# A change to a kernel

A Trainium2 kernel in raw Bass. Each change is traced through the code before it is run; then its result is given, and at the end why.

## The inputs

From the reference program:

~~~python
kernel_name = 'mk_conv_preact_d2_conv_nhwc768_r4_8ce5f4'
~~~

The reference program's inputs, by name, type and shape:

~~~text
x: float32 [1, 16, 16, 192]
L0_conv_w_qkv: float32 [576, 192]
L0_conv_b_qkv: float32 [576]
L0_conv_w_pool_q: float32 [3, 3, 1, 16]
L0_conv_w_pool_k: float32 [3, 3, 1, 16]
L0_conv_w_pool_v: float32 [3, 3, 1, 16]
L0_conv_g_q: float32 [16]
L0_conv_b_q: float32 [16]
L0_conv_g_k: float32 [16]
L0_conv_b_k: float32 [16]
L0_conv_g_v: float32 [16]
L0_conv_b_v: float32 [16]
L0_conv_rel_pos_h: float32 [127, 16]
L0_conv_rel_pos_w: float32 [127, 16]
L0_conv_w_proj: float32 [192, 192]
L0_conv_b_proj: float32 [192]
L1_conv_qkv_w: float32 [192, 576]
L1_conv_qkv_b: float32 [576]
L1_conv_FacTu_w: float32 [192, 16]
L1_conv_q_facts_w: float32 [16, 16]
L1_conv_v_facts_w: float32 [16, 16]
L1_conv_FacTv_w: float32 [16, 192]
L1_conv_rel_pos_h: float32 [95, 16]
L1_conv_rel_pos_w: float32 [95, 16]
L1_conv_proj_w: float32 [192, 192]
L1_conv_proj_b: float32 [192]
~~~

## The kernel

This version passes the check below. Parts that the changes do not touch are left out, as marked.

~~~python
from contextlib import ExitStack
import concourse.bass as bass
from concourse import mybir
F32 = mybir.dt.float32
F32R = mybir.dt.float32r
ALU = mybir.AluOpType
ACT = mybir.ActivationFunctionType
AXX = mybir.AxisListType.X
SIDE = 16
TOK = SIDE * SIDE
DIM = 192
HEADS = 12
HD = DIM // HEADS
HALF = DIM // 2
GROUP = 6
QT = TOK // 128
HG = HEADS // 4
REL = 2 * SIDE - 1
PADDED = SIDE + 2
TAPS = 9
EPS = 1e-5
T0, T1, T2, C, E = range(5)
STAGE_TILES = (T0, T1, T2)
FIRST = {T0: 0, T1: 128, T2: 256, C: 2 * DIM, E: 2 * DIM + 128}
ROWS = {T0: 128, T1: 128, T2: 128, C: 128, E: 64}
PE_TAPS = {T0: range(0, 3), T1: range(0, 5), C: (), T2: (), E: ()}
DVE_TAPS = {T0: range(3, 9), T1: range(5, 9), C: range(0, 5), T2: range(0, 6)}
POOL_TAPS = {C: range(5, 9), T2: range(6, 9), E: range(0, 9)}
MATRICES = 5
ID0, CEN0, AVG0, SUM0 = 0, 128, 256, 384
NCST = SUM0 + 128
TAP0 = 0
BQKV0, LNG0, LNB0 = 45, 50, 55
BQKV1 = 60
MASK = 63
GRP0 = 65
NVEC = GRP0 + HALF
def q_place(h):
    return STAGE_TILES[h // 4], h % 4
def k_place(h):
    return STAGE_TILES[h // 4], 4 + h % 4
def attention_blocks(nc, x_t, w_qkv0, w_qkv1, consts, hots, vectors, neg_hot, rel, lora, biases, v_bias1, w_proj, w_proj_q, out_t):
    with ExitStack() as ctx:
        def sb(name, shape, dt=F32):
            return ctx.enter_context(nc.sbuf_tensor(name, shape, dt))
        def sem(name):
            return ctx.enter_context(nc.semaphore(name))
        def sems(name):
            return [sem(f"{name}_{b}") for b in range(2)]
# ... lines 50 to 61 left out
        vec = sb("vec", [128, NVEC])
# ... lines 63 to 71 left out
        lo_t = sb("lo_t", [16, 2, DIM])
        vb1 = sb("vb1", [128, DIM])
        wp = sb("wp", [128, 2, HG, DIM])
        wpq = sb("wpq", [128, 2, DIM])
        taps_m = sb("taps_m", [128, MATRICES, 128])
        pick = sb("pick", [128, 4, 8, 64], F32R)
        warm = sb("warm", [128, 128], mybir.dt.bfloat16)
        pad = sb("pad", [128, 5, PADDED, PADDED])
        conv = sb("conv", [128, 4, TOK])
        conv_p = sb("conv_p", [128, 3, TOK])
        tap_p = sb("tap_p", [128, 2, TOK])
        cen_e = sb("cen_e", [64, TOK])
        sq = sb("sq", [128, 5, TOK])
        lnl = sb("lnl", [128, 5, TOK])
        rstd = sb("rstd", [128, 5, TOK])
        nrm = sb("nrm", [128, 5, TOK])
        full = sb("full", [128, 2, TOK])
        qf = sb("qf", [128, 2, TOK])
        hi = sb("hi", [128, 3, TOK], F32R)
# ... lines 91 to 102 left out
        bank = [ctx.enter_context(nc.psum_tensor(f"bank{i}", [128, 512], F32)) for i in range(8)]
        ring = [bank[6], bank[0], bank[1], bank[4]]
        key_banks = bank[2:4]
        mt_ps = bank[2][0:4, 0:TOK]
        y_ps = [bank[7][0:HALF, 0:TOK], bank[6][0:HALF, 0:TOK]]
        o_ps = [bank[5][:, 0:TOK], bank[5][:, 0:TOK], bank[1][:, 0:TOK]]
        sum_ps = [bank[5][:, 0:TOK], bank[5][:, 0:TOK], bank[0][:, 0:TOK]]
        qkv_ps = {T0: bank[0][:, 0:TOK], C: bank[2][:, 0:TOK], T1: bank[1][:, 0:TOK], T2: bank[3][:, 0:TOK],
                  E: bank[7][:, TOK:2 * TOK]}
        qkv1_ps = {T0: bank[3][:, 0:TOK], T1: bank[2][:, 0:TOK], T2: bank[5][:, 0:TOK]}
        cen_ps = {t: bank[i][:, 0:TOK] for t, i in ((T0, 0), (T1, 5), (C, 2), (T2, 7), (E, 5))}
        var_ps = {T0: bank[1][:, 0:TOK], T1: bank[3][:, 0:TOK], C: bank[3][:, 0:TOK], T2: bank[7][:, TOK:2 * TOK],
                  E: bank[5][:, 0:TOK]}
        turn_ps, group_ps, v_ps = bank[5], bank[4][0:HALF], bank[7]
        ident = cst[:, ID0:ID0 + 128]
        centre = cst[:, CEN0:CEN0 + 128]
        average = cst[:, AVG0:AVG0 + 128]
        group_avg = vec[0:HALF, GRP0:GRP0 + HALF]
        sum_sel = cst[:, SUM0:SUM0 + 128]
        d_w0, d_cst, d_vec, d_w1 = map(sem, ("d_w0", "d_cst", "d_vec", "d_w1"))
        d_x = [sem("d_x_0"), sem("d_x_1")]
        d_nhot, d_rel, d_lora, d_vb, d_wp, d_wpq = map(sem, ("d_nhot", "d_rel", "d_lora", "d_vb", "d_wp", "d_wpq"))
# ... lines 125 to 136 left out
        taps_a = sem("taps_a")
# ... lines 138 to 143 left out
        lora_c = sem("lora_c")
        lora_w = sem("lora_w")
        w1_set = sem("w1_set")
        padded = sem("padded")
        conv_step = {t: sem(f"conv_step_{n}") for t, n in ((T0, "t0"), (T1, "t1"), (C, "c"), (T2, "t2"))}
        p_tap = sem("p_tap")
        p_sum = sem("p_sum")
# ... lines 151 to 156 left out
        scaled = sem("scaled")
# ... lines 158 to 181 left out
        normed = sems("normed")
        y_done = sems("y_done")
        x_set = sem("x_set")
        out_ready = sems("out_ready")
        order0 = [T0, C, T1, T2, E]
        cen_order = [T0, T1, C, T2, E]
        n_cen = {t: i + 1 for i, t in enumerate(cen_order)}
        n_padded = {t: i + 1 for i, t in enumerate(order0)}
        conv_slot = {T0: 0, T1: 1, C: 2, T2: 3}
        pool_order = [C, T2, E]
        def pool_sums(t):
            return sum(len(POOL_TAPS[u]) for u in pool_order[:pool_order.index(t) + 1])
        def unit_rel_dst(g, r):
            return qs[0:64, 4 * g:4 * g + 4, 128 * r:128 * r + 128]
        def ring_bank(g, n):
            return ring[n % 4]
        def unit_rel_src(g, r):
            return ring_bank(g, 2 + r)[0:64, :].rearrange("p (n h) -> p h n", h=4)
        lora_ps = bank[7][0:HALF, 0:2 * DIM].rearrange("p (t n) -> p t n", t=2)
        block = ctx.enter_context(nc.Block())
        @block.sync
        def _(sp):
            sp.dma_start(xs[0][0:HALF, 0], x_t[0:HALF]).then_inc(d_x[0], 16)
            sp.dma_start(w0[:, :, 0:2 * DIM], w_qkv0.rearrange("(t p) n -> p t n", p=HALF)[:, :, 0:2 * DIM]).then_inc(d_w0, 16)
            sp.dma_start(w0[:, :, 2 * DIM:], w_qkv0.rearrange("(t p) n -> p t n", p=HALF)[:, :, 2 * DIM:]).then_inc(d_w0, 16)
            sp.dma_start(relt[64:128, :, :], rel).then_inc(d_rel, 16)
            sp.dma_start(w1[:], w_qkv1.rearrange("(t p) n -> p t n", p=HALF)).then_inc(d_w1, 16)
            sp.dma_start(vb1[:], v_bias1).then_inc(d_vb, 16)
            sp.dma_start(add_w[HALF:HALF + 1].rearrange("p b t n -> p (b t n)"), biases).then_inc(d_bias, 16)
            for t in range(2):
                sp.wait_ge(out_ready[t], 1)
                sp.dma_start(out_t[t * HALF:(t + 1) * HALF, :], xs[2][0:HALF, t, :]).then_inc(d_out, 16)
            sp.wait_ge(d_out, 32)
        @block.gpsimd
        def _(pool):
            pool.memset(warm[:], 0.0).then_inc(warm_set, 1)
            pool.memset(pad[:], 0.0).then_inc(zeroed, 1)
            pool.memset(rel_w[:, 0::2, :, 0:32].bitcast(F32), 0.0).then_inc(rel_zeroed, 1)
            pool.memset(pick[:].bitcast(F32), 0.0).then_inc(zeroed, 1)
            pool.memset(ones[:], 1.0)
            pool.memset(va[:], 0.0).then_inc(zeroed, 1)
            pool.wait_ge(zeroed, 3)
            pool.memset(va[:, :, :, HD:HD + 1], 1.0).then_inc(ones_set, 1)
            pool.wait_ge(xn_set[0], 2)
            pool.dma_start(ks[0:64], hots.rearrange("p (h n) -> p h n", h=HEADS)).then_inc(d_hot, 16)
            pool.wait_ge(ones_set, 1)
            pool.wait_ge(rel_split, 1)
            def windows(b):
                for k in (2 * b, 2 * b + 1):
                    row = relt_s[64:128, k, 0:1]
                    src = bass.AP(row.tensor, row.offset, [list(row.ap[0]), [1, SIDE], [1, SIDE]])
                    first = 32 if k % 2 == 0 else 0
                    for c in (first, first + 16):
                        pool.tensor_copy(rel_w[64:128, k, :, c:c + 16], src).then_inc(rel_set, 1)
            windows(0)
            def convolve_pool(t):
                r, s = ROWS[t], pool_order.index(t)
                acc = conv_p[0:r, s, :]
                sums_before = pool_sums(t) - len(POOL_TAPS[t])
                taps_before = sums_before - s
                pool.wait_ge(padded, n_padded[t])
                if s >= 1:
                    pool.wait_ge(p_sum, sums_before)
                for i, k in enumerate(POOL_TAPS[t]):
                    src = pad[0:r, t, k // 3:k // 3 + SIDE, k % 3:k % 3 + SIDE]
                    w = vec[0:r, TAP0 + 9 * t + k:TAP0 + 9 * t + k + 1]
                    if i == 0:
                        pool.tensor_scalar(acc.rearrange("p (a c) -> p a c", a=SIDE), src, w, None, ALU.mult).then_inc(p_sum, 1)
                    else:
                        if i >= 3:
                            pool.wait_ge(p_sum, sums_before + i - 1)
                        tap = tap_p[0:r, i % 2, :]
                        pool.tensor_scalar(tap.rearrange("p (a c) -> p a c", a=SIDE), src, w, None, ALU.mult).then_inc(p_tap, 1)
                        pool.wait_ge(p_tap, taps_before + i)
                        pool.wait_ge(p_sum, sums_before + i)
                        pool.tensor_tensor(acc, acc, tap, ALU.add).then_inc(p_sum, 1)
            pool.wait_ge(rel_set, 4)
            convolve_pool(C)
            pool.memset(mt[:].bitcast(F32), 0.0).then_inc(mt_zeroed, 1)
            pool.wait_ge(mt_zeroed, 1)
            convolve_pool(T2)
            pool.wait_ge(p_sum, pool_sums(T2))
            pool.wait_ge(d_cst, 16)
            ident_four = bass.AP(ident.tensor, ident.offset, [[ident.ap[0][0], HALF], [0, 4], [1, HALF]])
            pool.tensor_copy(add_w[0:HALF].rearrange("p b t n -> p (b t) n"),
                             ident_four).then_inc(add_set, 1)
            pool.wait_ge(add_set, 1)
            convolve_pool(E)
            pool.wait_ge(p_sum, pool_sums(E))
            windows(1)
        @block.scalar
        def _(act):
            act.preload_act_table_set("natural_log_exp_and_others")
            act.dma_start(xs[0][0:HALF, 1], x_t[HALF:]).then_inc(d_x[1], 16)
            act.dma_start(vec[:], vectors).then_inc(d_vec, 16)
            act.dma_start(cst[:], consts).then_inc(d_cst, 16)
            act.dma_start(lo_w[:], lora).then_inc(d_lora, 16)
            act.dma_start(nhot[:], neg_hot).then_inc(d_nhot, 16)
            act.dma_start(wp[:], w_proj).then_inc(d_wp, 16)
            act.dma_start(wpq[:], w_proj_q).then_inc(d_wpq, 16)
            def group_rstd(b):
                act.wait_ge(gn_var[b], 1)
                act.activation(glog[:], gvar[:], ACT.Ln).then_inc(gn_log[b], 1)
                act.wait_ge(gn_log[b], 1)
                act.activation(grstd[:], glog[:], ACT.Exp, scale=-0.5).then_inc(gn_rstd[b], 1)
            def tile_stats(t):
                r, n = ROWS[t], n_cen[t]
                act.wait_ge(centred, n)
                act.activation(sq[0:r, t, :], cen_ps[t][0:r], ACT.Square).then_inc(squared, 1)
            def tile_rstd(t):
                r, n = ROWS[t], n_cen[t]
                act.wait_ge(varied, n)
                act.activation(lnl[0:r, t, :], var_ps[t][0:r], ACT.Ln, bias=vec[0:r, MASK + 1:MASK + 2]).then_inc(logged, 1)
                act.wait_ge(logged, n)
                act.activation(rstd[0:r, t, :], lnl[0:r, t, :], ACT.Exp, scale=-0.5).then_inc(rstd_set, 1)
            def move(b, g, n):
                act.wait_ge(picked[b], 2 * g + n + 1)
                act.activation((qs, ks)[n][64:128, 4 * g:4 * g + 4:2, :],
                               ring_bank(g, n)[0:64, :].rearrange("p (h n) -> p h n", h=2), ACT.Copy).then_inc(moved_a[b], 1)
            def rel_high(b, g, r):
                act.wait_ge(rel_done[b], 2 * g + r + 1)
                act.activation(unit_rel_dst(g, r), unit_rel_src(g, r), ACT.Copy).then_inc(rel_h[b], 1)
            def copy_maxima(b, g):
                act.wait_ge(max_t[b], g + 1)
                if b == 0 and g == 0:
                    act.wait_ge(mt_zeroed, 1)
                act.activation(mt[0:4, g, :], mt_ps, ACT.Copy).then_inc(max_c[b], 1)
            def exponentials(b, h):
                act.wait_ge(keyed[b], h + 1)
                act.activation(pt[:, h, :, :], key_banks[h % 2][:, :].rearrange("p (k n) -> p k n", k=QT),
                               ACT.Exp).then_inc(exped[b], 1)
            def o_copy(b, g):
                act.wait_ge(weighed[b], g + 1)
                act.activation(os_[:, g, :], o_ps[g], ACT.Copy).then_inc(o_copied[b], 1)
            def group_tail(b, g):
                act.wait_ge(summed[b], g + 1)
                act.activation(slog[:, g, :], sum_ps[g], ACT.Ln).then_inc(s_logged[b], 1)
                act.wait_ge(s_logged[b], g + 1)
                act.activation(srec[:, g, :], slog[:, g, :], ACT.Exp, scale=-1.0).then_inc(s_rec[b], 1)
            def stage(b, s, between={}):
                g = s - 1
                move(b, s, 0)
                move(b, s, 1)
                if g >= 1:
                    group_tail(b, g - 1)
                if 0 in between:
                    between[0]()
                if g >= 0:
                    copy_maxima(b, g)
                rel_high(b, s, 0)
                if 4 in between:
                    between[4]()
                rel_high(b, s, 1)
                if 1 in between:
                    between[1]()
                if g >= 0:
                    exponentials(b, 4 * g)
                    exponentials(b, 4 * g + 1)
                if 2 in between:
                    between[2]()
                if g >= 0:
                    exponentials(b, 4 * g + 2)
                    exponentials(b, 4 * g + 3)
                if 3 in between:
                    between[3]()
                if g >= 0:
                    o_copy(b, g)
            def last_stage(b):
                copy_maxima(b, HG - 1)
                for j in range(4):
                    exponentials(b, 4 * (HG - 1) + j)
                group_tail(b, HG - 2)
                group_tail(b, HG - 1)
            def copy_lora():
                act.wait_ge(lora_t, 1)
                act.activation(lo_t[:], bank[7][0:16, 0:2 * DIM].rearrange("p (k n) -> p k n", k=2), ACT.Copy).then_inc(lora_c, 1)
            def set_picks():
                act.wait_ge(zeroed, 2)
                act.wait_ge(d_cst, 16)
                idv = ident.rearrange("p (i c) -> p i c", i=8)
                for v, blocks, scale in ((0, (0, 1), 1.0), (1, (2, 3), 1.0), (2, (0, 2), HD ** -0.5), (3, (1, 3), HD ** -0.5)):
                    for k in blocks:
                        act.activation(pick[:, v, :, 16 * k:16 * k + 16], idv, ACT.Copy, scale=scale).then_inc(picks_set, 1)
            def pad_tile(t):
                r = ROWS[t]
                act.wait_ge(projected[0], n_padded[t])
                act.wait_ge(d_vec, 16)
                act.activation(pad[0:r, t, 1:1 + SIDE, 1:1 + SIDE],
                               qkv_ps[t][0:r].rearrange("p (a c) -> p a c", a=SIDE), ACT.Identity,
                               bias=vec[0:r, BQKV0 + t:BQKV0 + t + 1]).then_inc(padded, 1)
            def tap_matrices(first):
                act.wait_ge(d_cst, 16)
                act.wait_ge(d_vec, 16)
                for k in range(first, MATRICES):
                    act.activation(taps_m[:, k, :], centre, ACT.Copy,
                                   scale=vec[:, TAP0 + k:TAP0 + k + 1]).then_inc(taps_a, 1)
            def high(t):
                act.wait_ge(scaled, n_cen[t])
                act.activation(hi[:, t, :], nrm[:, t, :], ACT.Identity,
                               bias=vec[:, LNB0 + t:LNB0 + t + 1]).then_inc(hi_set[0], 1)
            def residual(t):
                to = qf[0:64, 0] if t == T0 else qf[64:128, 0] if t == T1 else qf[0:64, 1]
                act.wait_ge(scaled, n_cen[t])
                act.activation(to, nrm[0:64, t, :], ACT.Identity, bias=vec[0:64, LNB0 + t:LNB0 + t + 1]).then_inc(qf_set, 1)
            def stats_e():
                tile_stats(E)
                act.activation(cen_e[:], cen_ps[E][0:64], ACT.Copy).then_inc(e_copied, 1)
            def v_to_tokens_e():
                act.wait_ge(v_turned, 2)
                act.wait_ge(ones_set, 1)
# ... lines 392 to 396 left out
            pad_tile(C)
            pad_tile(T1)
            set_picks()
            tile_stats(T0)
            tap_matrices(PE_TAPS[T0].stop)
            tile_rstd(T0)
            pad_tile(T2)
            high(T0)
            copy_lora()
            def k_stats():
                tile_rstd(T1)
            def after_first():
                high(T1)
                residual(T0)
                pad_tile(E)
            def c_in():
                tile_stats(C)
                tile_rstd(C)
            stage(0, 0, {0: lambda: tile_stats(T1), 4: k_stats, 1: after_first, 3: c_in})
            stage(0, 1, {0: lambda: residual(T1), 1: lambda: tile_stats(T2), 2: lambda: tile_rstd(T2), 3: lambda: high(T2)})
            stage(0, 2, {1: stats_e, 2: lambda: tile_rstd(E), 3: v_to_tokens_e})
            residual(T2)
            last_stage(0)
            for t in range(2):
                act.wait_ge(gn_stat[1], t + 1)
                act.activation(xs[1][0:HALF, t, :], y_ps[t], ACT.Copy).then_inc(x_set, 1)
            group_rstd(1)
            def high1(t):
                act.wait_ge(projected[1], t + 1)
                act.activation(hi[:, t, :], qkv1_ps[t], ACT.Identity,
                               bias=vec[:, BQKV1 + t:BQKV1 + t + 1]).then_inc(hi_set[1], 1)
            high1(T0)
            high1(T1)
# ... lines 430 to 436 left out
        def _(dve):
            def stream(b, t):
                return xs[0][0:HALF, t, :] if b == 0 else y_ps[t]
            def group_norm_in(b):
                for t in range(2):
                    if b == 0:
                        dve.wait_ge(d_x[t], 16)
                    if b == 1:
                        dve.wait_ge(y_done[0], t + 1)
                    dve.bn_stats(stats[:, t, :], stream(b, t)).then_inc(gn_stat[b], 1)
                for t in range(2):
                    dve.wait_ge(gn_stat[b], t + 1)
                    dve.bn_aggr(mom[:, t, :], stats[:, t, :]).then_inc(gn_mom[b], 1)
                dve.wait_ge(gn_mom[b], 2)
                dve.tensor_tensor(sums[:], mom[:, :, 0], mom[:, :, 0], ALU.mult).then_inc(gn_in[b], 1)
            def group_norm_out(b):
# ... lines 453 to 460 left out
                for t in range(2):
                    if b == 1:
                        dve.wait_ge(x_set, t + 1)
                    dve.tensor_scalar(xn[:, t, :], stream(b, t), gmean[:, t:t + 1], grstd[:, t:t + 1],
                                      ALU.subtract, ALU.mult).then_inc(xn_set[b], 1)
            def normalise(t):
                r, n = ROWS[t], n_cen[t]
                dve.wait_ge(rstd_set, n)
                dve.scalar_tensor_tensor(out=nrm[0:r, t, :], in0=cen_e[:] if t == E else cen_ps[t][0:r],
                                         scalar=vec[0:r, LNG0 + t:LNG0 + t + 1], in1=rstd[0:r, t, :],
                                         op0=ALU.mult, op1=ALU.mult).then_inc(scaled, 1)
            def value(t):
                r = ROWS[t]
                dve.wait_ge(scaled, n_cen[t])
                dve.tensor_scalar(full[0:r, (C, E).index(t), :], nrm[0:r, t, :], vec[0:r, LNB0 + t:LNB0 + t + 1], None,
                                  ALU.add).then_inc(full_set, 1)
            def move(b, g, n):
                dve.wait_ge(picked[b], 2 * g + n + 1)
                dve.tensor_copy((qs, ks)[n][64:128, 4 * g + 1:4 * g + 4:2, :],
                                ring_bank(g, n)[64:128, :].rearrange("p (h n) -> p h n", h=2)).then_inc(moved_d[b], 1)
# ... lines 481 to 485 left out
            def maximum(b, h):
                dve.wait_ge(scored[b], h + 1)
                dve.tensor_reduce(mx[:, h, :], ring_bank(h // 4, 4 + h % 4)[:, :].rearrange("p (q n) -> p q n", q=QT),
                                  AXX, ALU.max).then_inc(maxed[b], 1)
            def o_norm(b, g):
                dve.wait_ge(s_rec[b], g + 1)
                if g == HG - 1:
                    dve.wait_ge(weighed[b], g + 1)
                dve.tensor_tensor(on[:, g, :], o_ps[g] if g == HG - 1 else os_[:, g, :], srec[:, g, :],
                                  ALU.mult).then_inc(normed[b], 1)
            def stage(b, s, between={}):
                move(b, s, 0)
                if 0 in between:
                    between[0]()
                move(b, s, 1)
                if 1 in between:
                    between[1]()
                rel_low(b, s, 0)
                if 4 in between:
                    between[4]()
                rel_low(b, s, 1)
                if s >= 2:
                    o_norm(b, s - 2)
                if 2 in between:
                    between[2]()
                maximum(b, 4 * s)
                maximum(b, 4 * s + 1)
                if 3 in between:
                    between[3]()
                maximum(b, 4 * s + 2)
                maximum(b, 4 * s + 3)
# ... lines 517 to 520 left out
            dve.wait_ge(d_cst, 16)
            dve.wait_ge(d_vec, 16)
            for k in PE_TAPS[T0]:
                dve.tensor_scalar(taps_m[:, k, :], centre, vec[:, TAP0 + k:TAP0 + k + 1], None,
                                  ALU.mult).then_inc(taps_d, 1)
            def taps(t, first, last):
                dst = conv[:, conv_slot[t], :].rearrange("p (a c) -> p a c", a=SIDE)
                for i, k in list(enumerate(DVE_TAPS[t]))[first:last]:
                    src = pad[:, t, k // 3:k // 3 + SIDE, k % 3:k % 3 + SIDE]
                    w = vec[:, TAP0 + 9 * t + k:TAP0 + 9 * t + k + 1]
                    if i == 0:
                        dve.wait_ge(padded, n_padded[t])
                        dve.tensor_scalar(dst, src, w, None, ALU.mult).then_inc(conv_step[t], 1)
                    else:
                        dve.wait_ge(conv_step[t], i)
                        dve.scalar_tensor_tensor(out=dst, in0=src, scalar=w, in1=dst, op0=ALU.mult,
                                                 op1=ALU.add).then_inc(conv_step[t], 1)
# ... lines 538 to 541 left out
            dve.scalar_tensor_tensor(out=relt_s[64:128].rearrange("p a b -> p (a b)"),
# ... lines 543 to 545 left out
                                     op0=ALU.mult, op1=ALU.add).then_inc(rel_split, 1)
            def add_lora(k):
                dve.wait_ge(d_w1, 16)
                dve.wait_ge(lora_w, k + 1)
                if k == 0:
                    for_w = w1[:, :, 0:2 * DIM].rearrange("p t (s n) -> p t s n", s=HG)[:, :, :, 0:64]
                    dve.tensor_tensor(for_w, lora_ps.rearrange("p t (s n) -> p t s n", s=HG), for_w, ALU.add).then_inc(w1_set, 1)
                else:
                    for_w = w1[:, :, 2 * DIM:3 * DIM]
                    dve.tensor_tensor(for_w, lora_ps, for_w, ALU.add).then_inc(w1_set, 1)
            def low(t):
                dve.wait_ge(hi_set[0], t + 1)
                dve.scalar_tensor_tensor(out=lo[:, t, :], in0=nrm[:, t, :], scalar=vec[:, LNB0 + t:LNB0 + t + 1],
                                         in1=hi[:, t, :].bitcast(F32), op0=ALU.add, op1=ALU.subtract).then_inc(lo_set[0], 1)
            taps(T1, 0, 4)
            normalise(T0)
            dve.wait_ge(d_cst, 16)
            dve.tensor_copy(ident_r[:], ident).then_inc(id_set, 1)
            low(T0)
            taps(C, 0, 1)
            def v_to_tokens():
                dve.wait_ge(ones_set, 1)
                dve.wait_ge(v_turned, 1)
                dve.tensor_copy(va[:, :, 0:8, 0:HD],
                                turn_ps[:, 0:QT * HD * 8].rearrange("p (q h c) -> p q h c", q=QT, c=HD)).then_inc(v_set[0], 1)
            def t1_norm():
                normalise(T1)
            def t1_low():
                low(T1)
                taps(C, 3, 5)
            def masks():
                dve.wait_ge(d_nhot, 16)
                dve.tensor_copy(nhot_r[:], nhot[:].rearrange("p (j n) -> p j n", j=4)).then_inc(id_set, 1)
            def c_norm():
                normalise(C)
                value(C)
            def t2_in():
                v_to_tokens()
                low(T2)
            stage(0, 0, {1: lambda: taps(C, 1, 3), 4: t1_norm, 2: t1_low, 3: masks})
            taps(T2, 0, 3)
            c_norm()
            stage(0, 1, {0: lambda: taps(T2, 3, 5), 1: lambda: taps(T2, 5, 6), 2: lambda: normalise(T2), 3: t2_in})
            add_lora(0)
            stage(0, 2, {1: lambda: add_lora(1), 2: lambda: (normalise(E), value(E))})
            o_norm(0, HG - 2)
            o_norm(0, HG - 1)
            group_norm_in(1)
            group_norm_out(1)
            def low1(t):
                dve.wait_ge(hi_set[1], t + 1)
                dve.scalar_tensor_tensor(out=lo[:, t, :], in0=qkv1_ps[t],
                                         scalar=vec[:, BQKV1 + t:BQKV1 + t + 1],
                                         in1=hi[:, t, :].bitcast(F32), op0=ALU.add, op1=ALU.subtract).then_inc(lo_set[1], 1)
# ... lines 600 to 617 left out
        def _(pe):
            warm_row = warm[:, 0:1]
            warm_again = bass.AP(warm_row.tensor, warm_row.offset, [list(warm_row.ap[0]), [0, 4], [1, 128]])
            def warm_up(n, to=bank[6]):
                for _ in range(n):
                    pe.matmul(to[:, :], warm[:], warm_again, start=True, stop=True)
            def group_sums(b):
                pe.wait_ge(gn_in[b], 1)
                if b == 0:
                    pe.wait_ge(d_vec, 16)
                pe.matmul(group_ps[:, 0:4], group_avg, mom[:].rearrange("p t k -> p (t k)"), start=True, stop=False)
                pe.matmul(group_ps[:, 1:4:2], group_avg, sums[:], start=False, stop=True).then_inc(gn_sum[b], 1)
# ... lines 630 to 635 left out
                                   start=(k == 0), stop=(k == 1))
                    if k == 1:
                        mm.then_inc(projected[b], 1)
            def convolve(t, first, last):
                for k in PE_TAPS[t][first:last]:
                    if k == 0:
                        pe.wait_ge(padded, n_padded[t])
                    if t == T0:
                        pe.wait_ge(taps_d, k + 1)
                    if t == T1 and k == PE_TAPS[T0].stop:
                        pe.wait_ge(taps_a, MATRICES - PE_TAPS[T0].stop)
                    pe.matmul(cen_ps[t], taps_m[:, k, :], pad[:, t, k // 3:k // 3 + SIDE, k % 3:k % 3 + SIDE],
                              start=(k == 0), stop=False, skip_group_check=True)
            def centre_tile(t):
                r = ROWS[t]
                parts = []
                if t in DVE_TAPS:
                    pe.wait_ge(conv_step[t], len(DVE_TAPS[t]))
                    parts.append(conv[0:r, conv_slot[t], :])
                if t in POOL_TAPS:
                    pe.wait_ge(p_sum, pool_sums(t))
                    parts.append(conv_p[0:r, pool_order.index(t), :])
                if t == T2:
                    pe.wait_ge(lora_c, 1)
                if t == E:
                    pe.wait_ge(s_logged[0], 1)
                for n, part in enumerate(parts):
                    mm = pe.matmul(cen_ps[t][0:r], centre[0:r, 0:r], part, start=(n == 0 and not PE_TAPS[t]),
                                   stop=(n == len(parts) - 1), skip_group_check=True)
                mm.then_inc(centred, 1)
            def variance(t):
                r = ROWS[t]
                pe.wait_ge(squared, n_cen[t])
                if t == C:
                    pe.wait_ge(logged, n_cen[T1])
                if t == T2:
                    pe.wait_ge(padded, n_padded[E])
                if t == E:
                    pe.wait_ge(e_copied, 1)
                pe.matmul(var_ps[t][0:r, :], average[0:r, 0:r], sq[0:r, t, :], start=True, stop=True).then_inc(varied, 1)
            def turn(t):
                r, n = ROWS[t], (C, E).index(t)
                pe.wait_ge(full_set, n + 1)
                for q in range(QT):
                    mm = pe.transpose(turn_ps[:, q * r:(q + 1) * r], full[0:r, n, q * 128:(q + 1) * 128],
                                      ident[0:r, 0:r])
                mm.then_inc(v_turned, 1)
# ... lines 683 to 696 left out
            def pick_unit(b, g, n):
# ... lines 698 to 707 left out
                mm.then_inc(picked[b], 1)
            def rel_unit(b, g, r):
                if r == 0:
                    pe.wait_ge(moved_a[b], 2 * g + 1)
                    pe.wait_ge(moved_d[b], 2 * g + 1)
                    if g == 0:
                        pe.wait_ge(rel_set, 4 * b + 4)
                ring_free(b, g, 2 + r)
                heads = qs[64:128, 4 * g:4 * g + 4, :].rearrange("p h (y x) -> p x y h", x=SIDE)
                out = ring_bank(g, 2 + r)[0:64, :]
                by_x = out[0:32].rearrange("p (y x h) -> p x y h", y=8, x=SIDE)
                for i in range(8):
                    y = 8 * r + i
                    pe.matmul(out[:, 64 * i:64 * i + 64], rel_w[64:128, 2 * b, SIDE - 1 - y, 0:64],
                              heads[:, :, y, :], start=True, stop=False, skip_group_check=True)
                for x in range(SIDE):
                    mm = pe.matmul(by_x[:, x], rel_w[64:128, 2 * b + 1, SIDE - 1 - x, 0:32], heads[:, x, 8 * r:8 * r + 8, :],
                                   start=False, stop=True, skip_group_check=True)
                mm.then_inc(rel_done[b], 1)
            def score(b, h):
                g, n = h // 4, 4 + h % 4
                if h % 4 == 0:
                    pe.wait_ge(rel_l[b], 2 * g + 2)
                    pe.wait_ge(moved_a[b], 2 * g + 2)
                    pe.wait_ge(moved_d[b], 2 * g + 2)
                    pe.wait_ge(d_hot, 16)
                ring_free(b, g, n)
                for q in range(QT):
                    mm = pe.matmul(ring_bank(g, n)[:, q * TOK:(q + 1) * TOK], qs[:, h, q * 128:(q + 1) * 128], ks[:, h, :],
                                   start=True, stop=True)
                mm.then_inc(scored[b], 1)
            def turn_maxima(b, g):
                pe.wait_ge(maxed[b], 4 * g + 4)
                if b == 0 and g == 0:
                    pe.wait_ge(scaled, n_cen[C])
                    pe.wait_ge(id_set, 2)
                if g >= 1:
                    pe.wait_ge(exped[b], 4 * g - 1)
                for q in range(QT):
                    mm = pe.matmul(mt_ps[:, q * 128:(q + 1) * 128], mx[:, 4 * g:4 * g + 4, q], ident_r[:],
                                   start=True, stop=True)
                mm.then_inc(max_t[b], 1)
            def score_by_key(b, h):
                g, j = h // 4, h % 4
                if j == 0:
                    pe.wait_ge(max_c[b], g + 1)
                if b == 0 and h == 1:
                    pe.wait_ge(logged, n_cen[C])
                if h >= 2:
                    pe.wait_ge(exped[b], h - 1)
                for k in range(QT):
                    dst = key_banks[h % 2][:, k * TOK:(k + 1) * TOK]
                    pe.matmul(dst, ks[:, h, k * 128:(k + 1) * 128], qs[:, h, :], start=True, stop=False)
                    mm = pe.matmul(dst, nhot_r[:, j, :], mt[:, g, :], start=False, stop=True)
                mm.then_inc(keyed[b], 1)
            def weigh(b, g):
                pe.wait_ge(exped[b], 4 * g + 4)
                pe.wait_ge(v_set[b], 1 if b == 0 and g == 0 else 2)
                if b == 1 and g == 0:
                    pe.wait_ge(lo_set[1], 3)
                if g == 1:
                    pe.wait_ge(s_logged[b], 1)
                for k in range(QT):
                    for j in range(4):
                        mm = pe.matmul(o_ps[g][32 * j:32 * j + 32, :], va[:, k, 4 * g + j, :], pt[:, 4 * g + j, k, :],
                                       start=(k == 0), stop=(k == QT - 1), skip_group_check=True)
                mm.then_inc(weighed[b], 1)
            def spread_sums(b, g):
                pe.wait_ge(o_copied[b], g + 1)
                pe.matmul(sum_ps[g], sum_sel, os_[:, g, :], start=True, stop=True).then_inc(summed[b], 1)
            first_y = [[True, True], [True, True]]
            def onto_y(b, t, weights, moving, stop=False):
                mm = pe.matmul(y_ps[t], weights, moving, start=first_y[b][t], stop=stop, skip_group_check=True)
                first_y[b][t] = False
                return mm
            def out_project(b, g, t):
                pe.wait_ge(normed[b], g + 1)
                pe.wait_ge(d_wp, 16)
                mm = onto_y(b, t, wp[:, b, g, t * HALF:(t + 1) * HALF], on[:, g, :], stop=(g == HG - 1))
                if g == HG - 1:
                    mm.then_inc(y_done[b], 1)
            def q_project(t):
                pe.wait_ge(d_wpq, 16)
                pe.wait_ge(qf_set, 3)
                for k, r in enumerate((128, 64)):
                    onto_y(0, t, wpq[0:r, k, t * HALF:(t + 1) * HALF], qf[0:r, k, :])
# ... lines 794 to 801 left out
            def stage(b, s, between={}):
                g = s - 1
                pick_unit(b, s, 0)
                if 0 in between:
                    between[0]()
                pick_unit(b, s, 1)
                if g >= 1:
                    spread_sums(b, g - 1)
                if 1 in between:
                    between[1]()
                if g >= 0:
                    turn_maxima(b, g)
                rel_unit(b, s, 0)
                if 2 in between:
                    between[2]()
                rel_unit(b, s, 1)
                if 6 in between:
                    between[6]()
                if g >= 0:
                    score_by_key(b, 4 * g)
                    score_by_key(b, 4 * g + 1)
                if 3 in between:
                    between[3]()
                if g >= 0:
                    score_by_key(b, 4 * g + 2)
                    score_by_key(b, 4 * g + 3)
                if 4 in between:
                    between[4]()
                score(b, 4 * s)
                score(b, 4 * s + 1)
                score(b, 4 * s + 2)
                if 5 in between:
                    between[5]()
                score(b, 4 * s + 3)
                if g >= 1:
                    out_project(b, g - 1, 0)
                if g >= 0:
                    weigh(b, g)
            def add_input(b, t):
                if b == 0:
                    pe.wait_ge(add_set, 1)
                    pe.wait_ge(d_bias, 16)
                    pe.wait_ge(x_ones, 2)
                else:
                    pe.wait_ge(x_set, 2)
                    pe.wait_ge(v_set[1], 2)
                if t == 1:
                    pe.wait_ge(maxed[b], 4 * (HG - 1) + 1)
                onto_y(b, t, add_w[:, b, t, :], xs[b][:, t, :])
            def last_stage(b):
                g = HG - 1
                add_input(b, 1)
                out_project(b, 0, 1)
                turn_maxima(b, g)
                spread_sums(b, g - 1)
                score_by_key(b, 4 * g)
                score_by_key(b, 4 * g + 1)
                score_by_key(b, 4 * g + 2)
                score_by_key(b, 4 * g + 3)
                if b == 0:
                    q_project(1)
                direct_sums(b, g)
                weigh(b, g)
                out_project(b, 1, 0)
                out_project(b, 1, 1)
                out_project(b, 2, 0)
                out_project(b, 2, 1)
            def lora_first():
# ... lines 870 to 873 left out
                mm.then_inc(lora_t, 1)
            def lora_second(k):
                pe.wait_ge(lora_c, 1)
                if k == 0:
                    pe.wait_ge(scaled, n_cen[T2])
                else:
                    pe.wait_ge(w1_set, 1)
                for t in range(2):
                    mm = pe.matmul(lora_ps[:, t, :], lo_t[:, k, t * HALF:(t + 1) * HALF], lo_w[:, DIM:2 * DIM],
                                   start=True, stop=True)
                mm.then_inc(lora_w, 1)
# ... lines 885 to 896 left out
            project(0, T2, (1,))
            lora_first()
            convolve(T1, 0, 4)
            def project_e():
                pe.wait_ge(lora_c, 1)
                project(0, E)
            def t1_centre():
                convolve(T1, 4, 5)
                centre_tile(T1)
            def q_and_e():
                pe.wait_ge(w1_set, 2)
                centre_tile(E)
            def x_and_e():
                variance(E)
                add_input(0, 0)
            stage(0, 0, {1: t1_centre, 2: lambda: variance(T1), 4: project_e})
            centre_tile(C)
            stage(0, 1, {0: lambda: variance(C), 6: lambda: centre_tile(T2), 3: lambda: variance(T2), 4: lambda: turn(C)})
            stage(0, 2, {0: lambda: lora_second(0), 1: lambda: lora_second(1), 2: q_and_e, 3: x_and_e, 5: lambda: turn(E)})
            q_project(0)
            last_stage(0)
            warm_up(5, bank[2])
            group_sums(1)
            warm_up(5, bank[2])
            project(1, T0)
            project(1, T1)
            def project_rest():
                project(1, T2)
                warm_up(2, bank[2])
            def project_v(q):
                for k in range(2):
                    mm = pe.matmul(v_ps[:, q * DIM:(q + 1) * DIM], xn[:, k, q * 128:(q + 1) * 128],
                                   w1[:, k, 2 * DIM:3 * DIM], start=(k == 0), stop=(k == 1))
                if q == 1:
                    mm.then_inc(v_proj, 1)
            project_v(0)
            stage(1, 0, {0: lambda: project_v(1), 4: project_rest, 5: lambda: warm_up(1, bank[2])})
            stage(1, 1, {0: lambda: warm_up(2, bank[2]), 1: lambda: warm_up(3, bank[2]), 3: lambda: add_input(1, 0)})
            stage(1, 2)
            last_stage(1)
def shape_constants(np):
    cst = np.zeros((128, NCST), np.float32)
    r = np.arange(128)
    same = (r[:, None] // HD == r[None, :] // HD).astype(np.float32) / HD
    cst[:, ID0:ID0 + 128] = np.eye(128, dtype=np.float32)
    cst[:, CEN0:CEN0 + 128] = np.eye(128, dtype=np.float32) - same
    cst[:, AVG0:AVG0 + 128] = same
    c = np.arange(HALF)
    vec = np.zeros((128, NVEC), np.float32)
    vec[:HALF, GRP0:GRP0 + HALF] = (c[:, None] // GROUP == c[None, :] // GROUP) / np.float32(GROUP)
    cst[:, SUM0:SUM0 + 128] = r[:, None] == r[None, :] // 32 * 32 + HD
    t = np.arange(TOK)
    hots = np.zeros((64, TOK), np.float32)
    for k in range(SIDE):
        for b in range(2):
            hots[16 * b + k] = t % SIDE == k
            hots[32 + 16 * b + k] = t // SIDE == k
    hot = np.zeros((128, 4, 128), np.float32)
    for j in range(4):
        hot[j, j] = -1.0
    return cst, np.tile(hots, (1, HEADS)), hot.reshape(128, 512), vec
def kernel(**inputs):
# ... lines 959 to 962 left out
    cst, hots, hot, vec = shape_constants(np)
    heads_of = {T0: ("q", "k", 0), T1: ("q", "k", 4), T2: ("q", "k", 8), C: ("v", "v", 0), E: ("v", None, 8)}
    columns = []
    for t in (T0, T1, T2, C, E):
        for n, name in enumerate(heads_of[t][0:2]):
# ... lines 968 to 974 left out
            vec[rows, TAP0 + 9 * t:TAP0 + 9 * t + TAPS] = np.tile(taps.T, (4, 1))
            vec[rows, BQKV0 + t] = a["L0_conv_b_qkv"][col:col + 64]
            vec[rows, LNG0 + t] = np.tile(a[f"L0_conv_g_{name}"], 4)
            vec[rows, LNB0 + t] = np.tile(a[f"L0_conv_b_{name}"], 4)
# ... lines 979 to 983 left out
    for k, name in enumerate(("L0_conv_rel_pos_h", "L0_conv_rel_pos_w", "L1_conv_rel_pos_h", "L1_conv_rel_pos_w")):
        rel[:, k] = np.tile(a[name][REL - 1::-1].T, (4, 1))
# ... lines 986 to 1004 left out
    args = [nc.dram_tensor(k, v.shape, F32, kind="ExternalInput").ap() for k, v in arrays.items()]
    out = nc.dram_tensor("out_t", (DIM, TOK), F32, kind="ExternalOutput").ap()
# ... lines 1007 to 1011 left out
~~~

## The check

Each version is built for the chip and then run in the instruction-level simulator with its race detector on. The run must end, and the outputs must be finite and agree with the reference within bounds. A version can fail by a data race, a semaphore race, a deadlock, NaN or inf, wrong values, a read of memory that it has not written, or a refusal by the build. The simulator fills memory that was never written with NaN and refuses most reads of bytes that still belong to an earlier tile.

## Change 1, to the kernel above

~~~diff
--- before.py
+++ after.py
@@ -23,10 +23,10 @@
 STAGE_TILES = (T0, T1, T2)
 FIRST = {T0: 0, T1: 128, T2: 256, C: 2 * DIM, E: 2 * DIM + 128}
 ROWS = {T0: 128, T1: 128, T2: 128, C: 128, E: 64}
-PE_TAPS = {T0: range(0, 3), T1: range(0, 5), C: (), T2: (), E: ()}
-DVE_TAPS = {T0: range(3, 9), T1: range(5, 9), C: range(0, 5), T2: range(0, 6)}
-POOL_TAPS = {C: range(5, 9), T2: range(6, 9), E: range(0, 9)}
-MATRICES = 5
+PE_TAPS = {T0: range(0, 3), T1: range(0, 5), C: (), T2: range(0, 6), E: ()}
+DVE_TAPS = {T0: range(3, 9), T1: range(5, 9), C: range(0, 3), T2: range(6, 9)}
+POOL_TAPS = {C: range(3, 9), E: range(0, 9)}
+MATRICES = 6
 ID0, CEN0, AVG0, SUM0 = 0, 128, 256, 384
 NCST = SUM0 + 128
 TAP0 = 0
@@ -78,7 +78,7 @@
         warm = sb("warm", [128, 128], mybir.dt.bfloat16)
         pad = sb("pad", [128, 5, PADDED, PADDED])
         conv = sb("conv", [128, 4, TOK])
-        conv_p = sb("conv_p", [128, 3, TOK])
+        conv_p = sb("conv_p", [128, 2, TOK])
         tap_p = sb("tap_p", [128, 2, TOK])
         cen_e = sb("cen_e", [64, TOK])
         sq = sb("sq", [128, 5, TOK])
@@ -110,7 +110,7 @@
         qkv_ps = {T0: bank[0][:, 0:TOK], C: bank[2][:, 0:TOK], T1: bank[1][:, 0:TOK], T2: bank[3][:, 0:TOK],
                   E: bank[7][:, TOK:2 * TOK]}
         qkv1_ps = {T0: bank[3][:, 0:TOK], T1: bank[2][:, 0:TOK], T2: bank[5][:, 0:TOK]}
-        cen_ps = {t: bank[i][:, 0:TOK] for t, i in ((T0, 0), (T1, 5), (C, 2), (T2, 7), (E, 5))}
+        cen_ps = {t: bank[i][:, 0:TOK] for t, i in ((T0, 0), (T1, 5), (C, 5), (T2, 7), (E, 5))}
         var_ps = {T0: bank[1][:, 0:TOK], T1: bank[3][:, 0:TOK], C: bank[3][:, 0:TOK], T2: bank[7][:, TOK:2 * TOK],
                   E: bank[5][:, 0:TOK]}
         turn_ps, group_ps, v_ps = bank[5], bank[4][0:HALF], bank[7]
@@ -188,7 +188,7 @@
         n_cen = {t: i + 1 for i, t in enumerate(cen_order)}
         n_padded = {t: i + 1 for i, t in enumerate(order0)}
         conv_slot = {T0: 0, T1: 1, C: 2, T2: 3}
-        pool_order = [C, T2, E]
+        pool_order = [C, E]
         def pool_sums(t):
             return sum(len(POOL_TAPS[u]) for u in pool_order[:pool_order.index(t) + 1])
         def unit_rel_dst(g, r):
@@ -202,6 +202,7 @@
         @block.sync
         def _(sp):
             sp.dma_start(xs[0][0:HALF, 0], x_t[0:HALF]).then_inc(d_x[0], 16)
+            sp.dma_start(vec[:], vectors).then_inc(d_vec, 16)
             sp.dma_start(w0[:, :, 0:2 * DIM], w_qkv0.rearrange("(t p) n -> p t n", p=HALF)[:, :, 0:2 * DIM]).then_inc(d_w0, 16)
             sp.dma_start(w0[:, :, 2 * DIM:], w_qkv0.rearrange("(t p) n -> p t n", p=HALF)[:, :, 2 * DIM:]).then_inc(d_w0, 16)
             sp.dma_start(relt[64:128, :, :], rel).then_inc(d_rel, 16)
@@ -259,8 +260,6 @@
             convolve_pool(C)
             pool.memset(mt[:].bitcast(F32), 0.0).then_inc(mt_zeroed, 1)
             pool.wait_ge(mt_zeroed, 1)
-            convolve_pool(T2)
-            pool.wait_ge(p_sum, pool_sums(T2))
             pool.wait_ge(d_cst, 16)
             ident_four = bass.AP(ident.tensor, ident.offset, [[ident.ap[0][0], HALF], [0, 4], [1, HALF]])
             pool.tensor_copy(add_w[0:HALF].rearrange("p b t n -> p (b t) n"),
@@ -273,7 +272,6 @@
         def _(act):
             act.preload_act_table_set("natural_log_exp_and_others")
             act.dma_start(xs[0][0:HALF, 1], x_t[HALF:]).then_inc(d_x[1], 16)
-            act.dma_start(vec[:], vectors).then_inc(d_vec, 16)
             act.dma_start(cst[:], consts).then_inc(d_cst, 16)
             act.dma_start(lo_w[:], lora).then_inc(d_lora, 16)
             act.dma_start(nhot[:], neg_hot).then_inc(d_nhot, 16)
@@ -329,14 +327,12 @@
                 if g >= 0:
                     copy_maxima(b, g)
                 rel_high(b, s, 0)
-                if 4 in between:
-                    between[4]()
-                rel_high(b, s, 1)
                 if 1 in between:
                     between[1]()
                 if g >= 0:
                     exponentials(b, 4 * g)
                     exponentials(b, 4 * g + 1)
+                rel_high(b, s, 1)
                 if 2 in between:
                     between[2]()
                 if g >= 0:
@@ -346,6 +342,8 @@
                     between[3]()
                 if g >= 0:
                     o_copy(b, g)
+                if 4 in between:
+                    between[4]()
             def last_stage(b):
                 copy_maxima(b, HG - 1)
                 for j in range(4):
@@ -403,19 +401,19 @@
             pad_tile(T2)
             high(T0)
             copy_lora()
-            def k_stats():
-                tile_rstd(T1)
-            def after_first():
+            def first_done():
                 high(T1)
+                pad_tile(E)
                 residual(T0)
-                pad_tile(E)
             def c_in():
                 tile_stats(C)
                 tile_rstd(C)
-            stage(0, 0, {0: lambda: tile_stats(T1), 4: k_stats, 1: after_first, 3: c_in})
-            stage(0, 1, {0: lambda: residual(T1), 1: lambda: tile_stats(T2), 2: lambda: tile_rstd(T2), 3: lambda: high(T2)})
-            stage(0, 2, {1: stats_e, 2: lambda: tile_rstd(E), 3: v_to_tokens_e})
-            residual(T2)
+            def t2_in():
+                tile_rstd(T2)
+                high(T2)
+            stage(0, 0, {0: lambda: tile_stats(T1), 1: lambda: tile_rstd(T1), 2: first_done})
+            stage(0, 1, {0: c_in, 2: lambda: tile_stats(T2), 3: t2_in, 4: lambda: residual(T1)})
+            stage(0, 2, {0: lambda: residual(T2), 1: stats_e, 2: lambda: tile_rstd(E), 3: v_to_tokens_e})
             last_stage(0)
             for t in range(2):
                 act.wait_ge(gn_stat[1], t + 1)
@@ -568,11 +566,6 @@
                 dve.wait_ge(v_turned, 1)
                 dve.tensor_copy(va[:, :, 0:8, 0:HD],
                                 turn_ps[:, 0:QT * HD * 8].rearrange("p (q h c) -> p q h c", q=QT, c=HD)).then_inc(v_set[0], 1)
-            def t1_norm():
-                normalise(T1)
-            def t1_low():
-                low(T1)
-                taps(C, 3, 5)
             def masks():
                 dve.wait_ge(d_nhot, 16)
                 dve.tensor_copy(nhot_r[:], nhot[:].rearrange("p (j n) -> p j n", j=4)).then_inc(id_set, 1)
@@ -580,14 +573,18 @@
                 normalise(C)
                 value(C)
             def t2_in():
+                normalise(T2)
+                low(T2)
+            def e_norm():
+                normalise(E)
+                value(E)
+            def v_and_t2():
                 v_to_tokens()
-                low(T2)
-            stage(0, 0, {1: lambda: taps(C, 1, 3), 4: t1_norm, 2: t1_low, 3: masks})
-            taps(T2, 0, 3)
-            c_norm()
-            stage(0, 1, {0: lambda: taps(T2, 3, 5), 1: lambda: taps(T2, 5, 6), 2: lambda: normalise(T2), 3: t2_in})
-            add_lora(0)
-            stage(0, 2, {1: lambda: add_lora(1), 2: lambda: (normalise(E), value(E))})
+                taps(T2, 2, 3)
+            stage(0, 0, {1: lambda: taps(C, 1, 3), 4: lambda: normalise(T1), 2: lambda: low(T1), 3: masks})
+            stage(0, 1, {1: c_norm, 4: lambda: taps(T2, 0, 3), 2: v_to_tokens, 3: t2_in})
+            stage(0, 2, {2: e_norm, 3: lambda: add_lora(0)})
+            add_lora(1)
             o_norm(0, HG - 2)
             o_norm(0, HG - 1)
             group_norm_in(1)
@@ -642,8 +639,11 @@
                         pe.wait_ge(padded, n_padded[t])
                     if t == T0:
                         pe.wait_ge(taps_d, k + 1)
-                    if t == T1 and k == PE_TAPS[T0].stop:
-                        pe.wait_ge(taps_a, MATRICES - PE_TAPS[T0].stop)
+                    elif k >= PE_TAPS[T0].stop:
+                        pe.wait_ge(taps_a, k + 1 - PE_TAPS[T0].stop)
+                    if t == T2 and k == 0:
+                        pe.wait_ge(padded, n_padded[E])
+                        pe.wait_ge(lora_c, 1)
                     pe.matmul(cen_ps[t], taps_m[:, k, :], pad[:, t, k // 3:k // 3 + SIDE, k % 3:k % 3 + SIDE],
                               start=(k == 0), stop=False, skip_group_check=True)
             def centre_tile(t):
@@ -655,8 +655,8 @@
                 if t in POOL_TAPS:
                     pe.wait_ge(p_sum, pool_sums(t))
                     parts.append(conv_p[0:r, pool_order.index(t), :])
-                if t == T2:
-                    pe.wait_ge(lora_c, 1)
+                if t == C:
+                    pe.wait_ge(scaled, n_cen[T1])
                 if t == E:
                     pe.wait_ge(s_logged[0], 1)
                 for n, part in enumerate(parts):
@@ -739,7 +739,6 @@
             def turn_maxima(b, g):
                 pe.wait_ge(maxed[b], 4 * g + 4)
                 if b == 0 and g == 0:
-                    pe.wait_ge(scaled, n_cen[C])
                     pe.wait_ge(id_set, 2)
                 if g >= 1:
                     pe.wait_ge(exped[b], 4 * g - 1)
@@ -814,27 +813,29 @@
                 rel_unit(b, s, 0)
                 if 2 in between:
                     between[2]()
-                rel_unit(b, s, 1)
-                if 6 in between:
-                    between[6]()
                 if g >= 0:
                     score_by_key(b, 4 * g)
                     score_by_key(b, 4 * g + 1)
                 if 3 in between:
                     between[3]()
+                rel_unit(b, s, 1)
+                if 4 in between:
+                    between[4]()
                 if g >= 0:
                     score_by_key(b, 4 * g + 2)
                     score_by_key(b, 4 * g + 3)
-                if 4 in between:
-                    between[4]()
+                if 5 in between:
+                    between[5]()
                 score(b, 4 * s)
                 score(b, 4 * s + 1)
                 score(b, 4 * s + 2)
-                if 5 in between:
-                    between[5]()
+                if 6 in between:
+                    between[6]()
                 score(b, 4 * s + 3)
                 if g >= 1:
                     out_project(b, g - 1, 0)
+                if 7 in between:
+                    between[7]()
                 if g >= 0:
                     weigh(b, g)
             def add_input(b, t):
@@ -903,17 +904,26 @@
             def t1_centre():
                 convolve(T1, 4, 5)
                 centre_tile(T1)
-            def q_and_e():
-                pe.wait_ge(w1_set, 2)
-                centre_tile(E)
-            def x_and_e():
+            def e_and_t1():
+                variance(T1)
+                project_e()
+            def c_centre():
+                centre_tile(C)
+                convolve(T2, 0, 2)
+                variance(C)
+            def t2_centre():
+                centre_tile(T2)
+            def e_var():
                 variance(E)
-                add_input(0, 0)
-            stage(0, 0, {1: t1_centre, 2: lambda: variance(T1), 4: project_e})
-            centre_tile(C)
-            stage(0, 1, {0: lambda: variance(C), 6: lambda: centre_tile(T2), 3: lambda: variance(T2), 4: lambda: turn(C)})
-            stage(0, 2, {0: lambda: lora_second(0), 1: lambda: lora_second(1), 2: q_and_e, 3: x_and_e, 5: lambda: turn(E)})
+                lora_second(0)
+            def lora_and_x():
+                lora_second(1)
+            stage(0, 0, {1: t1_centre, 2: e_and_t1})
+            stage(0, 1, {1: c_centre, 3: lambda: convolve(T2, 2, 6), 4: t2_centre, 5: lambda: variance(T2), 6: lambda: turn(C)})
+            stage(0, 2, {2: lambda: centre_tile(E), 4: e_var, 6: lambda: turn(E), 7: lora_and_x})
+            pe.wait_ge(w1_set, 2)
             q_project(0)
+            add_input(0, 0)
             last_stage(0)
             warm_up(5, bank[2])
             group_sums(1)
@@ -930,8 +940,8 @@
                 if q == 1:
                     mm.then_inc(v_proj, 1)
             project_v(0)
-            stage(1, 0, {0: lambda: project_v(1), 4: project_rest, 5: lambda: warm_up(1, bank[2])})
-            stage(1, 1, {0: lambda: warm_up(2, bank[2]), 1: lambda: warm_up(3, bank[2]), 3: lambda: add_input(1, 0)})
+            stage(1, 0, {0: lambda: project_v(1), 2: project_rest, 6: lambda: warm_up(1, bank[2])})
+            stage(1, 1, {0: lambda: warm_up(2, bank[2]), 1: lambda: warm_up(3, bank[2]), 5: lambda: add_input(1, 0)})
             stage(1, 2)
             last_stage(1)
 def shape_constants(np):
~~~

### Trace

1. The diff, in order.
 - Tap tables: T2 gets PE taps 0-5 and DVE taps 6-8; C gets DVE 0-2 and Pool 3-8; Pool drops T2; `MATRICES` becomes 6 (`taps_m`).
 - `conv_p` shrinks to two slots, and `pool_order` becomes `[C, E]`.
 - `cen_ps[C]` moves from bank 2 to bank 5.
 - The `vec` DMA moves from ACT to SP (`d_vec`).
 - Pool loses `convolve_pool(T2)` and its `p_sum` wait.
 - ACT `stage`: `rel_high(b, s, 1)` follows two exponentials, slot 4 goes last, and the callbacks are regrouped.
 - DVE callbacks are regrouped; `add_lora(0)` sits in slot 3 of stage 2 and `add_lora(1)` after that stage.
 - PE `convolve`: new waits on `taps_a`, `padded` and `lora_c`. `centre_tile`: C waits on `scaled`, T2 loses `lora_c`. `turn_maxima` loses `scaled`.
 - PE `stage`: slots renumbered, and slot 7 added after `out_project`. The lora products, `add_input(0, 0)` and the `w1_set` 2 wait move.

2. Tap counts. `centre_tile(C)` waits for `conv_step[C]` 3, which `taps(C, 0, 1)` and `taps(C, 1, 3)` give, and for `p_sum` 6. E waits for 6 + 9 = 15. T2 waits for `conv_step[T2]` 3, from `taps(T2, 0, 3)` in DVE slot 4. `v_and_t2` is never called, so it adds nothing.

3. Matrices. `tap_matrices(3)` now writes k = 3, 4, 5. PE waits for `taps_a` `k + 1 - 3`, that is 1, 2, 3. T2 holds q and k heads like T0, so T0's tap columns serve it. Matrices 0-2 are covered by the earlier `taps_d` waits on PE. Space falls: 512 bytes more in `taps_m`, 1024 fewer in `conv_p`.

4. Does Pool index anything stale? `convolve_pool(E)` has s = 1, sums_before = 6 and taps_before = 5. C issues 6 `p_sum` and 5 `p_tap` increments. The numbers agree.

5. `vec` on SP keeps its increment of 16, and every printed reader still waits for `d_vec` 16 or follows such a wait on its queue.

6. Bank 5 for C. `centre_tile(C)` waits for `scaled` 2, so the DVE read of `cen_ps[T1]` is over; the ACT square of T1 precedes `varied` 2. `turn(C)` waits for `full_set` 1, which `value(C)` raises after waiting for `scaled` 3. `weigh(0, 0)` waits for `v_set` 1, after the DVE read of `turn_ps`. The C uses of bank 5 are ordered.

7. Bank 2 without the `scaled` wait in `turn_maxima`. The remaining old reader is `pad_tile(C)`. PE has waited for `p_sum` 6, and Pool raised it after `padded` 2. Closed through Pool.

8. Bank 7 for T2. `convolve(T2, 0, 2)` first waits for `padded` 5 and `lora_c` 1, so the E projection and the first lora result have been read. `variance(T2)` waits for `squared` 4. `lora_second(0)` waits for `scaled` 4, after both ACT and DVE have finished with T2's halves.

9. Does stage 1 hang? PE: picks, `centre_tile(C)`, two T2 taps, `variance(C)`, maxima, relative unit 0, keys 0 and 1, four T2 taps, relative unit 1, `centre_tile(T2)`, keys 2 and 3, `variance(T2)`, scores 4-6, `turn(C)`. ACT reaches `tile_stats(C)` after both moves, keys 0 and 1 feed exponentials 0 and 1 before `rel_high` 1, and `tile_stats(T2)` precedes exponential 2. DVE runs `c_norm` before its T2 taps and `v_to_tokens` after `rel_low` 1. `turn(C)` does not need a group 1 maximum from any printed wait. No cycle is visible; `ring_free` and `rel_low` are left out.

10. Stage 2 on PE (s = 2, g = 1), end part: slot 4 `variance(E)` then `lora_second(0)`; keys 6 and 7; scores 8, 9, 10; slot 6 `turn(E)`; score 11; `out_project(b, g - 1, 0)`; slot 7 `lora_second(1)`; `weigh(0, 1)`.

11. Memory in that part. `lora_ps = bank[7][0:HALF, 0:2 * DIM]` covers columns 0-383 of partitions 0-95. `y_ps[0]` is `bank[7][0:HALF, 0:TOK]`, columns 0-255 of the same partitions. They overlap in all of `y_ps[0]`.

12. Is the DVE read of `lora_ps` over when `out_project(0, 0, 0)` writes `y_ps[0]`? The read is `dve.tensor_tensor(for_w, lora_ps...` in `add_lora(0)`. DVE stage 2 runs `o_norm(0, 0)`, then slot 2 `e_norm`, `maximum` 8 and 9, then slot 3 `add_lora(0)`. `out_project` waits only for `normed[0]` 1, raised by `o_norm(0, 0)`, and for `d_wp`. `turn(E)` waits for `full_set` 2, raised in `e_norm`. Both precede `add_lora(0)` on DVE, so neither covers it. Score 11 has no printed wait on `w1_set`, and its bank is `ring[3]`, not bank 7; `ring_free` is left out. The first printed `w1_set` wait is in `lora_second(1)`, after this write.

13. So the PE write to columns 0-255 of bank 7 and the DVE read of columns 0-383 are unordered. The Trainium skill's PSUM page says two engines on one bank and quadrant at once raise a collision error, and asks for a semaphore guard by bank. In the old order `q_and_e` waited for `w1_set` 2 before `add_input(0, 0)`, the first y write.

14. What of the values when timing is kind? `out_project(0, 0, 0)` is now the first `onto_y(0, 0)`, with start=True. `lora_second(1)` then writes columns 0-191 and 192-383, each with start=True, over that partial sum. The later `q_project(0)` uses start=False. By the skill's PSUM page the last start clears the bank's bits, so columns 0-191 are overwritten and 192-255 add onto lora data. Group 0's contribution to y half 0 is lost on every schedule, so the result is wrong as well.

15. After stage 2, `pe.wait_ge(w1_set, 2)` orders `q_project(0)` behind `add_lora(1)`; it comes too late for step 12. Remaining: `centre_tile(E)` waits for `s_logged` 1, so bank 5 is free. `variance(E)` waits for `e_copied`. In block 1, `add_input(1, 0)` still precedes any out projection, in slot 5 of stage 1.

16. Weighing. Two faults share one cause: the first y product now lies between the two lora products. The lost sum is certain in values, but outputs are compared only at the end of the run. The unordered read of `lora_ps` against the write of `y_ps[0]` comes earlier, in stage 2 of block 0, and the race detector should report it there. The forecast is a data race on bank 7, with wrong values as the alternative should the detector miss it.

Verdict before the run: it fails with a data race (chance of passing: 3 in 100).

### Result

The version failed with a data race.

~~~text
PsumBankConflict: PSUM bank conflict (core 0): DVE READ(bank7) and the earlier PE WRITE(bank7) both use PSUM bank 7, partitions 0-31, and nothing orders them: the earlier instruction is PE instruction #296 and engine DVE is only synchronized with PE instructions through #289.
Prior Instruction I-1064 :  PE Matmult wait:S[d_wp]>=16 out=[dt.float32@bank7_set:[[512, 96], [1, 256]]] in=[dt.float32@on_set:[[768, 128], [1, 256]], dt.float32@wp_set:[[1152, 128], [1, 96]]] start_tensor_calc=True stop_tensor_calc=False tile_size=(128, 128) tile_position=(0, 0) 
Current Instruction I-548 : DVE TensorTensor wait:S[lora_w]>=1 out=[dt.float32@w1_set:[[1152, 96], [576, 2], [128, 3], [1, 64]]] in=[dt.float32@bank7_set:[[512, 96], [1, 384]], dt.float32@w1_set:[[1152, 96], [576, 2], [128, 3], [1, 64]]] op=AluOpType.add  update:S[w1_set]++1
~~~

## Trying a fix

Steps 12 to 14 found it: I-1064 (PE #296) is `out_project(0, 0, 0)`, I-548 is `add_lora(0)`, and DVE is synchronized only through PE #289. Holding block 0's product back until `w1_set` 2 cures the race and the lost sum, without delaying `weigh(0, 1)`.

~~~diff
--- before.py
+++ after.py
@@ -833,5 +833,5 @@
                     between[6]()
                 score(b, 4 * s + 3)
-                if g >= 1:
+                if b == 1 and g >= 1:
                     out_project(b, g - 1, 0)
                 if 7 in between:
@@ -923,4 +923,5 @@
             stage(0, 2, {2: lambda: centre_tile(E), 4: e_var, 6: lambda: turn(E), 7: lora_and_x})
             pe.wait_ge(w1_set, 2)
+            out_project(0, 0, 0)
             q_project(0)
             add_input(0, 0)
~~~

Both lora products and both DVE reads now precede the first y write, which keeps start=True; every product is still issued once. `add_lora(1)` needs only scores 8 to 11 and `lora_w` 2, all queued before the PE wait, so no cycle arises. The remaining risk is a hidden fault in block 1, where `project_rest` moved to slot 2 and its `warm_up` writes bank 2, with the DVE order left out. Chance of passing: 80 in 100.

The patched version passed the check.

The passing run confirms that the reported pair is now ordered and that the outputs agree; the patched version was not run on a chip. The patch cures the fault. It gives up issuing block 0's product before `lora_second(1)`. A `w1_set` 2 wait at the end of slot 7, with the product after it, would also order the pair (not run), but puts `weigh(0, 1)` behind that wait. The forecast's "needs only" is false: `add_lora` also has `dve.wait_ge(d_w1, 16)` and follows DVE's earlier queue.

## Why change 1 failed

The deciding rule, that two engines on one PSUM bank and quadrant must be ordered, is in the message and the Trainium skill's PSUM page. In the original, `q_and_e` protected these lines with its wait for both DVE reads. A chip would be harmed: a possible collision by that page, or DVE adding y data into `w1`. By that page's start rule, `lora_second(1)` would also destroy the partial sum in any case (not run).

The trace in hindsight. The forecast was right. Steps 11 and 12 decided it. Step 12 left `ring_free` open; the message settles that no unseen wait ordered the pair. Step 5 is false for one reader: Pool reads `vec` in `convolve_pool` with no printed `d_vec` wait on its queue. It is covered through `padded`, which ACT raises after its own `d_vec` wait, so the move of the DMA is still safe. Step 9 rested partly on unseen `ring_free` and `rel_low`; the patched version, which keeps that stage 1 order, shows no deadlock there. The second fault, the lost group 0 sum of step 14, was not run by itself. The patched version does not have it, since its first y write follows both lora products.

To carry over. When work that uses a PSUM bank is moved, earlier or later, list the accesses to every other tensor in that bank that it now passes. Check that any two accesses by different engines that share a 32-partition quadrant of the bank are still ordered, one way or the other. Check too that no start=True product falls inside another tensor's open accumulation in the same bank and quadrant.
